# A change to a kernel

A Trainium2 kernel in raw Bass. Each change is traced through the code before it is run; then its result is given, and at the end why.

## The inputs

From the reference program:

~~~python
kernel_name = 'mk_flamingo_gated_d1_seqx_r8_3669c9'
~~~

The reference program's inputs, by name, type and shape:

~~~text
x: float32 [32, 128, 128]
ctx_1024: float32 [32, 120, 128]
mask_SxS2_ik0: int32 [128, 120]
g_xattn: float32 [1]
g_ffn: float32 [1]
L0_xattn_Wq: float32 [128, 128]
L0_xattn_bq: float32 [128]
L0_xattn_Wk: float32 [128, 128]
L0_xattn_bk: float32 [128]
L0_xattn_Wv: float32 [128, 128]
L0_xattn_bv: float32 [128]
L0_xattn_Wo: float32 [128, 128]
L0_xattn_bo: float32 [128]
L0_ffn_gate_w: float32 [128, 8]
L0_ffn_gate_b: float32 [8]
L0_ffn_w1: float32 [8, 128, 512]
L0_ffn_b1: float32 [8, 512]
L0_ffn_w2: float32 [8, 512, 128]
L0_ffn_b2: float32 [8, 128]
~~~

## The kernel

This version passes the check below. Parts that the changes do not touch are left out, as marked.

~~~python
from contextlib import ExitStack
import concourse.bass as bass
from concourse import mybir
F32 = mybir.dt.float32
F32R = mybir.dt.float32r
I32 = mybir.dt.int32
U32 = mybir.dt.uint32
ALU = mybir.AluOpType
ACT = mybir.ActivationFunctionType
AX_X = mybir.AxisListType.X
B, LQ, D = 32, 128, 128
LK = 120
NH, DK = 16, 8
NE, FF = 8, 512
NC = FF // 128
GB = 4
NG = B // GB
HG = 4
NHG = NH // HG
NP = GB * NHG
TOK = GB * LQ
KEYS = GB * LK
EPS = 1e-5
MASKED = -1e30
NR = GB * NG + 6
EXTRAS = {0: (("V", 0), ("C", 1)), 1: (("K", 1), ("PROJ", -1)),
          2: (("Z", 1), ("Q", 1)), 3: (("Z2", -1), ("GATE", -1))}
FIRST = ("C", "K", "Z", "Q", "V")
SB = (5, 1, 2)
NB = len(SB)
SB0 = [sum(SB[:b]) for b in range(NB)]
LAST = [SB0[b] + SB[b] for b in range(NB)]
TS = 256
TH = TS // 128
FULL = [(2 * n * TOK - NE * (TS - 1)) // TS for n in LAST[:-1]]
HS = 128
SINGLES = NE + 1
PAIRED = ((2 * NG * TOK + NE * (HS - 1)) // HS - SINGLES + 1) // 2
NTB = [n - b for n, b in zip(FULL + [PAIRED], [0] + FULL)] + [SINGLES]
UNIT = [TS] * NB + [HS]
NPH = len(NTB)
NTM = max(NTB)
CAP = NG * TOK
NJ = CAP // TS
ROWS = NE * CAP + NE * TS
W_B1 = FF + NC * D
W_B2 = W_B1 + NC
WROW = W_B2 + D
NW = 6
NZ = 6
ROUTE_1, ROUTE = 4, 17
R_COUNT = 10
R_POS = 13
NTAB = 13
ZW, Z_TOK, Z_EXP = D + 4, D, D + 1
NYO = 10
NDP = NYO + 6
TRASH = 2 + NDP * TS
UB = GB // 2
NU = B // UB
NYG = 6
NPT = 8
ZROW = 8 * ZW
NIT = 48
LEAD = TH + 1
OPENING = ((-2, (0, 1)), (-1, (2,)))
CA = NC // TH
PAIRS = 4
DRAIN_PAIRS = {32: 4, 33: 3, 34: 3, 35: 2, 36: 2, 37: 2}
NEVER = 10 ** 6
def tile_order():
    pairs = NTB[NB - 1]
    run = -(-pairs // ((SINGLES + 1) // 2))
    order, single = [(b, i) for b in range(NB - 1) for i in range(NTB[b])], 0
    for i in range(pairs):
        order.append((NB - 1, i))
        if i % run == run - 1:
            two = range(single, min(single + 2, SINGLES))
            order += [(NB, c) for c in two]
            single += len(two)
    return order + [(NB, c) for c in range(single, SINGLES)]
TILES = tile_order()
NT = len(TILES)
def halves(n):
    return UNIT[TILES[n][0]] // HS
HALF = [(n, r) for n in range(NT) for r in range(halves(n))]
NH2 = len(HALF)
HALF0 = [HALF.index((n, 0)) for n in range(NT)] + [NH2]
SUBS = 2 * (NH2 + TH)
def round_plan():
    subs, k, j = {}, B, 0
    while j < SUBS and k < NR:
        n = 2 * DRAIN_PAIRS.get(k, PAIRS)
        subs[k] = list(range(j, min(j + n, SUBS)))
        j, k = j + n, k + 1
    return subs
PLAN = round_plan()
OPEN = B - 1
ROUND_OF = {j: k for k, js in PLAN.items() for j in js}
PLANNED = len(ROUND_OF)
FIRST_SUB = min(PLAN, default=B)
LAST_U = min(NHG * (FIRST_SUB - 1) + 1, NHG * B - 1)
STEPS = [o[0] for o in OPENING] + list(range(SUBS // 2))
STEP = {i: m for m, i in enumerate(STEPS)}
def rows_in(i):
    if i < 0:
        return dict(OPENING)[i]
    return (i + LEAD,) if i + LEAD < NH2 else ()
def rows_out(i):
    return i - TH if i >= TH else None
def chunks(i):
    n, r = HALF[i]
    each = NC // halves(n)
    return range(r * each, (r + 1) * each)
ZT_THROUGH = [sum(1 for i in STEPS[:m + 1] if rows_in(i)) for m in range(len(STEPS))]
YO_THROUGH = [sum(1 for i in STEPS[:m + 1] if rows_out(i) is not None) for m in range(len(STEPS))]
H_THROUGH = [sum(len(chunks(i)) for i in range(a + 1)) for a in range(NH2)]
STEP_OF_ROWS = {q: m for m, i in enumerate(STEPS) for q in rows_in(i)}
def late_u(a):
    return a % 2 == 0
def in_u(n):
    return n % 2 == 1 and n <= LAST_U
def prior_t(n):
    return max([m for m in range(max(n - 3, 0), n) if in_u(m) == in_u(n)], default=-1)
def sb_of(F):
    return max(b for b in range(NB) if SB0[b] <= F)
def entries_of(k):
    G, p = divmod(k, GB)
    found = []
    for one in EXTRAS[p]:
        F = G + one[1] if one else -1
# ... lines 132 to 138 left out
def riding(F):
    return ("RANK", F) not in ENTRY
def entry_order():
    order = [(name, 0) for name in FIRST]
    for k in range(NR):
        order += [key for key in entries_of(k) if key]
    return {key: n for n, key in enumerate(order)}
ENTRY = entry_order()
def rank_with(k):
    G, p = divmod(k + 1, GB)
    return G - 2 if p == 1 and 0 <= G - 2 < NG and riding(G - 2) else None
def at(group, per_group, k):
    return group * per_group + k
def wait(eng, sem, value):
    if value > 0:
        eng.wait_ge(sem, value)
def build(nc, x, ctx, mask, g_x, g_f, wq, bq, wk, bk, wv, bv, wo, bo, gate_w, gate_b, w1, b1, w2, b2,
          ident, sel, iota, hmask, out):
    with ExitStack() as es:
        def sb(name, shape, dt=F32):
            return es.enter_context(nc.sbuf_tensor(name, shape, dt))
        def ps(name):
            return es.enter_context(nc.psum_tensor(name, [128, 512], F32))
        def sem(name):
            return es.enter_context(nc.semaphore(name))
        zs = nc.dram_tensor("zs", [ROWS, ZW], F32, kind="Internal").ap()
        res = nc.dram_tensor("res", [TRASH + 2 * B * LQ, D], F32, kind="Internal").ap()
        wpk = nc.dram_tensor("wpk", [NE, 128, WROW], F32, kind="Internal").ap()
        b2d = nc.dram_tensor("b2d", [NE, D], F32, kind="Internal").ap()
        X = sb("X", [128, B, D])
        ctx_sb = sb("ctx_sb", [LK, B, D])
        I = sb("I", [128, 128])
# ... lines 171 to 185 left out
        hm = sb("hm", [128, HG])
# ... lines 187 to 209 left out
        eps4 = sb("eps4", [128, GB])
        mhalf4 = sb("mhalf4", [128, GB])
        stat1 = sb("stat1", [128, GB, 6])
        mv1 = sb("mv1", [128, NG, GB, 2])
        rstd1 = sb("rstd1", [128, NG, 2, GB])
# ... lines 215 to 217 left out
        z1 = sb("z1", [128, GB, D])
# ... lines 219 to 221 left out
        Q = sb("Q", [128, 2, TOK])
        Kb = sb("Kb", [128, 2, HG, KEYS])
        Kt = sb("Kt", [128, KEYS])
        Vm = sb("Vm", [LK, 2, GB * HG, NHG * (32 + DK)])
        oneV = sb("oneV", [LK, NHG, 32])
        nmax = sb("nmax", [128, 4, HG])
        P = sb("P", [128, 4, HG, LK])
        PT = sb("PT", [LK, NPT, HG * LQ])
        orec = sb("orec", [128, LQ])
        OT = sb("OT", [128, 2, TOK])
# ... lines 232 to 245 left out
        CU = sb("CU", [128, B + 1, NE], F32R)
# ... lines 247 to 266 left out
        tab = sb("tab", [128, NPH, 2, NTM], I32)
        wbuf = sb("wbuf", [128, NW, WROW])
        zin = sb("zin", [128, NZ, TH, ZW])
        zT = sb("zT", [128, 2, TS])
        H = sb("H", [128, 2, NC, TS])
        yo = sb("yo", [128, NYO, TH, D])
        dpos = sb("dpos", [128, NDP, TH], U32)
        dsum = sb("dsum", [128, NDP, TH])
        own_i = sb("own_i", [128, NDP * TH], I32)
        own = sb("own", [128, NDP, TH])
        yg = sb("yg", [128, NYG, UB, 2, D])
        spare = sb("spare", [128, 1])
        Sb = [ps(f"S{g}") for g in range(NHG)]
        Tb = ps("T")
        Eb = ps("E")
        Ob = ps("O")
        Ub = ps("U")
        in_begin = sem("in_begin")
        in_id = sem("in_id")
        in_first = sem("in_first")
        in_mask = sem("in_mask")
        in_wv = sem("in_wv")
        in_const = sem("in_const")
        in_x = [sem(f"in_x{r}") for r in range(2)]
        in_ctx = [sem(f"in_ctx{r}") for r in range(3)]
# ... lines 292 to 299 left out
        const_done = sem("const_done")
        bvo_ready = sem("bvo_ready")
        e_ready = sem("e_ready")
        e_free = sem("e_free")
        s_ready = sem("s_ready")
        s_free = sem("s_free")
        ln1_step = sem("ln1_step")
        rstd1_done = sem("rstd1_done")
        z1_done = sem("z1_done")
        max_done = sem("max_done")
        t_ready = sem("t_ready")
        pt_act = sem("pt_act")
        pt_dve = sem("pt_dve")
        pv_done = sem("pv_done")
        kb_done = sem("kb_done")
        kb_first = sem("kb_first")
        o_free = sem("o_free")
        orec_done = sem("orec_done")
        xb_done = sem("xb_done")
        ln2_step = sem("ln2_step")
        rstd2_done = sem("rstd2_done")
        z2_done = sem("z2_done")
        b2p_ready = sem("b2p_ready")
        route_step = sem("route_step")
        rank_read = sem("rank_read")
        ediff_done = sem("ediff_done")
        pw_step = sem("pw_step")
        table_step = sem("table_step")
        tot_read = sem("tot_read")
# ... lines 329 to 344 left out
        N_FIRST = 16 * 5
        N_CONST = 16 * 9
        N_WPK = 16 * (NE + 3)
        X_PARTS = ((GB, 2 * GB), (2 * GB, B))
        C_PARTS = ((0, GB), (GB, 2 * GB), (2 * GB, B))
        def group_x(G):
            return X[:, G * GB:(G + 1) * GB, :]
        def batch_x(G, i):
            return X[:, G * GB + i, :]
        def bank(*key):
            return Sb[ENTRY[key]] if ENTRY[key] < NHG else Eb
        def ranked(eng, F):
            if riding(F):
                eng.wait_ge(rank_read, sum(1 for f in range(F + 1) if riding(f)))
            else:
                freed(eng, "RANK", F)
        def ready(eng, *key):
            eng.wait_ge(e_ready, ENTRY[key] + 1)
        def freed(eng, *key):
            eng.wait_ge(e_free, ENTRY[key] + 1)
        def copied(eng, n):
            if n >= 0 and n % NHG >= 2:
                eng.wait_ge(pt_act, 2 * (n // NHG) + n % NHG - 1)
            elif n >= 0:
                eng.wait_ge(pt_dve, 2 * (n // NHG) + n % NHG + 1)
        def t_bank(n):
            return Ub if in_u(n) else Tb
        def u_bank(a):
            return Tb if late_u(a) else Ub
        def y_bank(m):
            return Sb[m % 2]
        def sent(r, n):
            return 16 * sum(halves(m) for m in range(r, n, NYO))
        def stored(eng):
            for r in range(NYO):
                wait(eng, y_out[r], sent(r, NT))
        def table_ready(eng, ph):
            eng.wait_ge(table_step, NTAB * (ph + 1))
        def zt_part(q):
            return zT[:, q // 2 % 2, q % 2 * HS:q % 2 * HS + HS]
        def h_part(q):
            return slice(q % 2 * HS, q % 2 * HS + HS)
        def unit_x(u):
            return X[:, u * UB:(u + 1) * UB, :]
# ... lines 389 to 421 left out
            def load_w(n):
                ph, i = TILES[n]
                wait(sp, yo_done, HALF0[max(n - NW + 1, 0)])
                if i == 0:
                    table_ready(sp, ph)
                e = sp.value_load(tab[0:1, ph, 1, i:i + 1], min_val=0, max_val=NE - 1)
                sp.dma_start(wbuf[:, n % NW, :], wpk[bass.ds(e, 1)].squeeze(0)).then_inc(w_in[n % NW], 16)
            def load_z(n):
                ph, i = TILES[n]
                if i == 0:
                    table_ready(sp, ph)
                    for q in range(2):
                        sp.wait_ge(scat[q], 16 * 2 * GB * ((LAST[min(ph, NB - 1)] + 1 - q) // 2))
                if n >= NZ:
                    sp.wait_ge(zt_done, ZT_THROUGH[STEP_OF_ROWS[HALF0[n - NZ + 1] - 1]])
                row = sp.value_load(tab[0:1, ph, 0, i:i + 1], min_val=0, max_val=ROWS - UNIT[ph])
                sp.dma_start(zin[:, n % NZ, 0:halves(n), :], zs[bass.ds(row, UNIT[ph])].rearrange("(h p) d -> p h d", p=128)
                             ).then_inc(z_in[n % NZ], 16)
            def load_results(u):
                if u >= NYG:
                    sp.wait_ge(comb_done, u - NYG + 1)
                sp.dma_start(yg[:, u % NYG, :, :, :].rearrange("p i k d -> p (i k) d"),
                             res[TRASH:].rearrange("(p c) d -> p c d", p=LQ)[:, 2 * UB * u:2 * UB * (u + 1), :]
                             ).then_inc(yg_in[u % NYG], 16)
            def result(u):
                sp.wait_ge(comb_done, u + 1)
                sp.dma_start(out[u * UB:(u + 1) * UB].rearrange("b q d -> q b d"), unit_x(u)).then_inc(out_done, 16)
# ... lines 449 to 468 left out
        def _(pe):
            mm = nc.tensor.matmul
            def entry(*key):
                if ENTRY[key] >= len(FIRST):
                    pe.wait_ge(e_free, ENTRY[key])
                return bank(*key)
            def z_entry(G):
                a = entry("Z", G)
                pe.wait_ge(z1_done, G + 1)
                for i in range(GB):
                    last = nc.tensor.transpose(a[:, i * LQ:(i + 1) * LQ], z1[:, i, :], I[:])
                last.then_inc(e_ready, 1)
            def c_entry(G):
                a = entry("C", G)
                pe.wait_ge(in_ctx[min(G, 2)], 16)
                for i in range(GB):
                    last = nc.tensor.transpose(a[:, i * LK:(i + 1) * LK], ctx_sb[:, G * GB + i, :], I[0:LK, 0:LK])
                last.then_inc(e_ready, 1)
            def k_entry(G):
                a = entry("K", G)
                freed(pe, "C", G)
                mm(a[:, 0:KEYS], wk_sb[:].rearrange("p g r -> p (g r)"), cT[:], start=True, stop=True).then_inc(e_ready, 1)
            def q_entry(G):
                a = entry("Q", G)
                freed(pe, "Z", G)
                mm(a[:], wq_sb[:].rearrange("p g r -> p (g r)"), z1T[:], start=True, stop=True).then_inc(e_ready, 1)
            def v_entry(G):
                a = entry("V", G)
                freed(pe, "C", G)
                for i in range(GB):
                    last = mm(a[0:LK, i * D:(i + 1) * D], cT[:, i * LK:(i + 1) * LK], wv_sb[:], start=True, stop=True)
                last.then_inc(e_ready, 1)
            def add_mask(n):
                if n < NHG:
                    freed(pe, FIRST[n], 0)
                else:
                    pe.wait_ge(s_free, n - NHG + 1)
                mm(Sb[n % NHG][:, 0:HG * LK].rearrange("p (j k) -> p j k", j=HG), I_r[:],
                   mb_r[:].unsqueeze(1).broadcast_to((128, HG, LK)), start=True, stop=False)
            def scores(k):
                G, i = divmod(k, GB)
                if i == 0:
                    freed(pe, "Q", G)
                    pe.wait_ge(kb_done, G + 1)
                    pe.wait_ge(kb_first, 1)
                for g in range(NHG):
                    r = slice(32 * g, 32 * g + 32)
                    mm(Sb[g][:, 0:HG * LK].rearrange("p (j k) -> p j k", j=HG), Q[r, G % 2, i * LQ:(i + 1) * LQ],
                       Kb[r, G % 2, :, i * LK:(i + 1) * LK], start=False, stop=True,
                       tile_position=(32 * g, 0)).then_inc(s_ready, 1)
            def transposes(n):
                pe.wait_ge(s_free, n + 1)
                copied(pe, prior_t(n))
                for j in range(HG):
                    last = nc.tensor.transpose(t_bank(n)[0:LK, j * LQ:(j + 1) * LQ], P[:, n % 4, j, :], I[:])
                last.then_inc(t_ready, 1)
# ... lines 525 to 536 left out
            def sums(k):
                for g in range(NHG):
                    for j in range(HG):
                        last = mm(Ob[32 * j:32 * j + 32, LQ:2 * LQ], oneV[:, g, :],
                                  PT[:, (NHG * k + g) % NPT, j * LQ:(j + 1) * LQ],
                                  start=(g == 0), stop=(g == NHG - 1), tile_position=(0, 32 * j))
                F = rank_with(k)
                if F is not None:
                    last = ranks(F, Ob[:, 2 * LQ:512])
                last.then_inc(pv_done, 1)
            def proj_entry(G):
                a = entry("PROJ", G)
                pe.wait_ge(o_free, at(G, GB, GB) + 1)
                for i in range(GB):
                    last = mm(a[:, i * D:(i + 1) * D], OT[:, G % 2, i * LQ:(i + 1) * LQ], wo_sb[:], start=True, stop=True)
                last.then_inc(e_ready, 1)
            def z2_entry(F):
                a = entry("Z2", F)
                pe.wait_ge(z2_done, F + 1)
                for i in range(GB):
                    last = nc.tensor.transpose(a[:, i * LQ:(i + 1) * LQ], z2[:, F % 2, i, 0:D], I[:])
                last.then_inc(e_ready, 1)
            def gate_entry(F):
                a = entry("GATE", F)
                freed(pe, "Z2", F)
                for i in range(GB):
                    last = mm(a[:, i * NE:(i + 1) * NE], z2T[:, i * LQ:(i + 1) * LQ], wg_sb[:], start=True, stop=True)
                last.then_inc(e_ready, 1)
            def ranks(F, a):
                c0 = F * GB
                pe.wait_ge(route_step, at(F, ROUTE, R_COUNT))
                mm(a[:, 0:GB * NE], tri[:], Mh[:].rearrange("p i e -> p (i e)"), start=True, stop=False)
                last = mm(a[:, 0:GB * NE], ones[:], CU[:, c0:c0 + GB, :].rearrange("p i e -> p (i e)"), start=False,
                          stop=True)
                if F + 1 in LAST:
                    last = mm(a[:, GB * NE:(GB + 1) * NE], ones[:], CU[:, c0 + GB, :], start=True, stop=True)
                return last
            def rank_entry(F):
                a = entry("RANK", F)
                ranks(F, a).then_inc(e_ready, 1)
# ... lines 577 to 594 left out
            def y_step(i):
                m = STEP[i]
                y = y_bank(m)
                if m >= 2:
                    wait(pe, yo_done, YO_THROUGH[m - 2])
                    wait(pe, zt_done, ZT_THROUGH[m - 2])
                else:
                    pe.wait_ge(s_free, NHG * (B - 1) + m + 1)
                q = rows_out(i)
                if q is not None:
                    n = HALF[q][0]
                    pe.wait_ge(h_done, H_THROUGH[HALF0[n + 1] - 1])
                    for c in range(NC):
                        last = mm(y[:, 2 * 128:3 * 128], H[:, q // 2 % 2, c, h_part(q)],
                                  wbuf[:, n % NW, FF + c * D:FF + (c + 1) * D], start=(c == 0), stop=(c == NC - 1))
                for q in rows_in(i):
                    n, h = HALF[q]
                    c0 = 3 if i != OPENING[0][0] else 2 + q % 2
                    pe.wait_ge(z_in[n % NZ], 16 * (n // NZ + 1))
                    last = nc.tensor.transpose(y[:, c0 * 128:(c0 + 1) * 128], zin[:, n % NZ, h, 0:D], I[:])
                last.then_inc(y_ready, 1)
            def pair(keys):
                for j in keys:
                    i, q = divmod(j, 2)
                    if q == 1:
                        y_step(i)
                    elif i < NH2:
                        first_product(i)
            def round_(k):
                ks = PLAN.get(k, [])
                old, new = 0 <= k - 1 < B, k + 1 < B
                first, second = entries_of(k)
                if first:
                    entries[first[0]](first[1])
                if old:
                    values(k - 1)
                    sums(k - 1)
                for g in range(NHG):
                    pair(ks[2 * g:2 * g + 2])
                    if new:
                        add_mask(NHG * (k + 1) + g)
                    if k < B:
                        transposes(NHG * k + g)
                    if g == 1 and second:
                        entries[second[0]](second[1])
                if k == 0:
                    pe.wait_ge(prep_dve, 16)
                    pe.wait_ge(b2t_done, 1)
                    mm(Ob[:, 0:D], bvb[:], wo_sb[:], start=True, stop=True).then_inc(bvo_ready, 1)
                if new:
                    scores(k + 1)
                if k == OPEN:
                    for i, _ in OPENING:
                        y_step(i)
            pe.wait_ge(in_id, 16)
            c_entry(0)
            pe.wait_ge(in_first, N_FIRST)
            k_entry(0)
            z_entry(0)
            pe.wait_ge(prep_dve, 5)
            add_mask(0)
            add_mask(1)
            q_entry(0)
            add_mask(2)
            add_mask(3)
            scores(0)
            pe.wait_ge(in_wv, 16)
            v_entry(0)
            pe.wait_ge(in_const, N_CONST)
            nc.tensor.transpose(Ob[0:NE, D:2 * D], b2_sb[:], I[:]).then_inc(b2p_ready, 1)
            for k in range(NR):
# ... lines 666 to 668 left out
        def _(act):
            def exps(n):
                act.wait_ge(max_done, n + 1)
                wait(act, t_ready, n - 3)
                a = Sb[n % NHG]
                for j in range(HG):
                    ins = nc.scalar.activation(P[:, n % 4, j, :], a[:, j * LK:(j + 1) * LK], ACT.Exp,
                                               bias=nmax[:, n % 4, j:j + 1])
                ins.then_inc(s_free, 1)
            def copy_pt(n):
                act.wait_ge(t_ready, n + 1)
                wait(act, pv_done, n // NHG - 1)
                nc.scalar.copy(PT[:, n % NPT, :], t_bank(n)[0:LK, :]).then_inc(pt_act, 1)
            def evict(name, G):
                key = (name, G)
                a = bank(*key)
                if name == "Z":
                    ready(act, *key)
                    nc.scalar.copy(z1T[:], a[:]).then_inc(e_free, 1)
                elif name == "V":
                    ready(act, *key)
                    if G == 0:
                        act.wait_ge(const_done, 3)
                    nc.scalar.copy(Vm[:, G % 2, :, :].rearrange("p b (g c) -> p (b g) c", g=NHG)[:, :, 0:DK],
                                   a[0:LK, :].rearrange("p (h d) -> p h d", d=DK)).then_inc(e_free, 1)
                elif name == "C":
                    ready(act, *key)
                    nc.scalar.copy(cT[:], a[:, 0:KEYS]).then_inc(e_free, 1)
                elif name == "K":
                    ready(act, *key)
                    wait(act, kb_done, G)
                    nc.scalar.activation(Kt[:], a[:, 0:KEYS], ACT.Identity, bias=bkn[:, 0:1]).then_inc(e_free, 1)
                elif name == "Z2":
                    ready(act, *key)
                    nc.scalar.copy(z2T[:], a[:]).then_inc(e_free, 1)
                elif name == "Q":
                    ready(act, *key)
                    nc.scalar.activation(Q[:, G % 2, :], a[:], ACT.Identity, bias=bqn[:, 0:1]).then_inc(e_free, 1)
            def hidden(a):
                n = HALF[a][0]
                act.wait_ge(u_ready, a + 1)
                q = (HALF0[n + 1] - 1 if halves(n) == TH else a) - 2 * TH
                if q >= 0:
                    act.wait_ge(y_ready, STEP[q + TH] + 1)
                w = halves(n) * HS
                for c, h in enumerate(chunks(a)):
                    half = H[:, a // 2 % 2, h, :] if halves(n) == TH else H[:, a // 2 % 2, h, h_part(a)]
                    nc.scalar.activation(half, u_bank(a)[:, c * w:(c + 1) * w], ACT.Relu,
                                         bias=wbuf[:, n % NW, W_B1 + h:W_B1 + h + 1]).then_inc(h_done, 1)
            def pair(keys):
                for j in keys:
                    if j % 2 == 0 and j // 2 < NH2:
                        hidden(j // 2)
            def round_(k):
                ks = PLAN.get(k, [])
                G, p = divmod(k, GB)
                first, second = entries_of(k)
                if k < B:
                    exps(NHG * k)
                pair(ks[0:1])
                if k < B:
                    exps(NHG * k + 1)
                if first:
                    evict(*first)
                if k == 0:
                    evict("V", 0)
                    act.wait_ge(in_const, N_CONST)
                    nc.scalar.activation(tx[:], gx[:], ACT.Tanh).then_inc(tanh_done, 1)
                    nc.scalar.activation(tf[:], gf[:], ACT.Tanh).then_inc(tanh_done, 1)
                    act.wait_ge(b2p_ready, 1)
                    nc.scalar.copy(b2t[:], Ob[0:NE, D:2 * D]).then_inc(b2t_done, 1)
                if k < B:
                    exps(NHG * k + 2)
                pair(ks[2:3])
                if k < B:
                    exps(NHG * k + 3)
                if second:
                    evict(*second)
                pair(ks[4:5])
                if k < B:
                    copy_pt(NHG * k + 2)
                    copy_pt(NHG * k + 3)
                pair(ks[6:7])
                if p == 0 and 0 <= G - 2 < NG:
                    act.wait_ge(route_step, at(G - 2, ROUTE, ROUTE_1))
                    nc.scalar.activation(ediff[:], diff[:], ACT.Exp).then_inc(ediff_done, 1)
            evict("C", 0)
            act.wait_ge(prep_dve, 3)
            evict("K", 0)
            evict("Z", 0)
            evict("Q", 0)
            for k in range(NR):
                round_(k)
            pair(range(PLANNED, SUBS))
            for u in range(NU):
                act.wait_ge(yg_in[u % NYG], 16 * (u // NYG + 1))
                for i in range(u * UB, (u + 1) * UB):
                    G, r = divmod(i, GB)
                    second = yg[:, u % NYG, i % UB, 1, :]
                    ins = nc.scalar.activation(second, second, ACT.Copy, scale=pw[:, G, 1, r:r + 1])
                ins.then_inc(weighed, 1)
        @block.gpsimd
        def _(pool):
            def rstd(mv, r, done, G):
                nc.gpsimd.tensor_tensor(r[:, 0, :], mv[:, :, 1], eps4[:], ALU.add).then_inc(done, 1)
                pool.wait_ge(done, at(G, 2, 1))
                nc.gpsimd.tensor_tensor(r[:, 1, :], r[:, 0, :], mhalf4[:], ALU.pow).then_inc(done, 1)
            def normalise(dst, G, mv, r, done, r_done, batches=range(GB)):
                pool.wait_ge(r_done, at(G, 2, 2))
                for i in batches:
                    ins = nc.gpsimd.tensor_scalar(dst[:, i, :], batch_x(G, i), mv[:, i, 0:1], r[:, 1, i:i + 1],
                                                  ALU.subtract, ALU.mult)
                if batches[-1] == GB - 1:
                    ins.then_inc(done, 1)
            def masked_keys(G, heads):
                if heads[0] == 0:
                    freed(pool, "K", G)
                    if G >= 2:
                        pool.wait_ge(s_ready, NP * (G - 1))
                for j in heads:
                    ins = nc.gpsimd.tensor_scalar(Kb[:, G % 2, j, :], Kt[:], hm[:, j:j + 1], None, ALU.mult)
                if heads[-1] == HG - 1:
                    ins.then_inc(kb_done, 1)
            def residual_base(G):
                if G >= 1:
                    freed(pool, "PROJ", G - 1)
                nc.gpsimd.tensor_tensor(xb[:], group_x(G), bo_sb[:].unsqueeze(1).broadcast_to((128, GB, D)),
                                        ALU.add).then_inc(xb_done, 1)
            def behind_sums(k):
                if 1 <= k <= B:
                    pool.wait_ge(pv_done, k)
            def scatter(F, part, parts):
                if part == 0:
                    if F == 0:
                        pool.wait_ge(zs_clear, 16)
                    pool.wait_ge(z2_done, F + 1)
                    pool.wait_ge(route_step, at(F, ROUTE, R_POS))
                for i in range(GB):
                    for k in range(2):
# ... lines 808 to 812 left out
            def scatter_out(i):
                q = rows_out(i)
                if q is None:
                    return
                n, h = HALF[q]
                pool.wait_ge(yo_done, q + 1)
                nc.gpsimd.indirect_dma_start(
                    out=res, out_offset=bass.IndirectOffsetOnAxis(ap=dpos[:, n % NDP, h:h + 1], axis=0),
                    in_=yo[:, n % NYO, h, :], in_offset=None).then_inc(y_out[n % NYO], 16)
            def half(F, n):
                if 0 <= F < NG - 1:
                    scatter(F, n, 2 * GB)
            def queries(G, batches):
                if 2 <= G < NG:
                    normalise(z1, G, mv1[:, G], rstd1[:, G], z1_done, rstd1_done, batches)
            def keys(G, j):
                if G < NG:
                    masked_keys(G, (j,))
            def rows(F):
                if 0 <= F < NG:
                    pool.wait_ge(ln2_step, at(F, 2, 2))
                    rstd(mv2[:], rstd2[:], rstd2_done, F)
                    if F >= 2:
                        pool.wait_ge(scat[F % 2], 16 * 2 * GB * (F // 2))
                    normalise(z2[:, F % 2, :, 0:D], F, mv2[:], rstd2[:], z2_done, rstd2_done)
            def round_(k):
                G, p = divmod(k, GB)
                if p == 0 and k < B:
                    if G >= 1:
                        ready(pool, "Z", G)
                    queries(G + 1, (0, 1))
                    behind_sums(k)
                    half(G - 3, 2)
                    queries(G + 1, (2,))
                    half(G - 3, 3)
                    queries(G + 1, (3,))
                    half(G - 3, 4)
                elif p == 1 and k < B:
                    behind_sums(k)
                    half(G - 3, 5)
                    keys(G + 1, 0)
                    half(G - 3, 6)
                    keys(G + 1, 1)
                    half(G - 3, 7)
                elif p == 2 and k < B:
                    rows(G - 1)
                    keys(G + 1, 2)
                elif p == 3 and k < B:
                    keys(G + 1, 3)
                    behind_sums(k)
                    half(G - 2, 0)
                    residual_base(G)
                    half(G - 2, 1)
                    if G + 2 < NG:
                        pool.wait_ge(ln1_step, at(G + 2, 2, 2))
                        rstd(mv1[:, G + 2], rstd1[:, G + 2], rstd1_done, G + 2)
                else:
                    if k == B:
                        behind_sums(k)
                        for n in range(2, 2 * GB):
                            half(G - 3, n)
                    elif k == B + 1:
                        rows(G - 1)
                    elif k == B + 2:
                        for n in range(2 * GB):
                            half(G - 2, n)
                    elif k == B + 5:
                        for part in range(GB):
                            scatter(G - 2, part, GB)
                for j in PLAN.get(k - 1, []) + (PLAN[k] if k == NR - 1 else []):
                    if j % 2:
                        scatter_out(j // 2)
            nc.gpsimd.memset(eps4[:], EPS)
            nc.gpsimd.memset(mhalf4[:], -0.5)
            nc.gpsimd.iota(it_i[:], pattern=[[1, NIT]], base=0, channel_multiplier=0).then_inc(prep_pool, 1)
            nc.gpsimd.iota(tri_i[:], pattern=[[1, 128]], base=0, channel_multiplier=-1).then_inc(prep_pool, 1)
            nc.gpsimd.iota(tok_i[:], pattern=[[2, B]], base=TRASH, channel_multiplier=2 * B)
            nc.gpsimd.iota(own_i[:], pattern=[[128, NDP * TH]], base=2, channel_multiplier=1).then_inc(prep_pool, 1)
            nc.gpsimd.memset(zero[:], 0.0).then_inc(prep_pool, 1)
            nc.gpsimd.memset(CU[:, 0, :].bitcast(F32), 0.0)
            nc.gpsimd.memset(z2[:, :, :, D:ZW], 0.0)
            nc.gpsimd.memset(oneV[:], 0.0).then_inc(const_done, 1)
            pool.wait_ge(const_done, 1)
            for g in range(NHG):
                nc.gpsimd.memset(oneV[:, g, DK * g:DK * g + DK], 1.0)
            pool.wait_ge(ln1_step, at(0, 2, 2))
            rstd(mv1[:, 0], rstd1[:, 0], rstd1_done, 0)
            nc.gpsimd.memset(Vm[:, 0, :, :], 0.0).then_inc(const_done, 1)
            freed(pool, "K", 0)
            nc.gpsimd.tensor_scalar(Kb[:, 0, 0, :], Kt[:], hm[:, 0:1], None, ALU.mult).then_inc(kb_done, 1)
            nc.gpsimd.memset(Vm[:, 1, :, :], 0.0).then_inc(const_done, 1)
            pool.wait_ge(ln1_step, at(1, 2, 2))
            rstd(mv1[:, 1], rstd1[:, 1], rstd1_done, 1)
            ready(pool, "Z", 0)
            normalise(z1, 1, mv1[:, 1], rstd1[:, 1], z1_done, rstd1_done)
            pool.wait_ge(prep_dve, 16)
            pool.wait_ge(o_free, 1)
            for k in range(NR):
                round_(k)
            for j in range(PLANNED, SUBS):
                if j % 2:
                    scatter_out(j // 2)
        @block.vector
        def _(dve):
            v = nc.vector
            def apart():
                v.memset(spare[0:1, :], 0.0)
            def stats(stat, mv, G, step):
                wait(dve, step, at(G, 2, 0))
                for i in range(GB):
                    ins = v.bn_stats(stat[:, i, :], batch_x(G, i))
                ins.then_inc(step, 1)
                dve.wait_ge(step, at(G, 2, 1))
                apart()
                for i in range(GB):
                    ins = v.bn_aggr(mv[:, i, :], stat[:, i, :])
                ins.then_inc(step, 1)
            def row_max(n):
                dve.wait_ge(s_ready, n + 1)
                if n >= 4:
                    dve.wait_ge(s_free, n - 3)
                v.tensor_reduce(nmax[:, n % 4, :], Sb[n % NHG][:, 0:HG * LK].rearrange("p (j k) -> p j k", j=HG),
                                AX_X, ALU.max, negate=True).then_inc(max_done, 1)
            def copy_pt(n):
                dve.wait_ge(t_ready, n + 1)
                wait(dve, pv_done, n // NHG - 1)
                v.tensor_copy(PT[:, n % NPT, :], t_bank(n)[0:LK, :]).then_inc(pt_dve, 1)
            def slots(F, a):
                ins = v.tensor_tensor(pe8[:], a[:, 0:GB * NE].rearrange("p (i e) -> p i e", i=GB),
                                      ebase[:].unsqueeze(1).broadcast_to((128, GB, NE)), ALU.add)
                if F + 1 in LAST:
                    ins = v.tensor_scalar(tot[:], a[:, GB * NE:(GB + 1) * NE],
                                          float(-HS if F + 1 == NG else 1 - TS), None, ALU.add)
                return ins
            def unload(k):
# ... lines 948 to 950 left out
                F = rank_with(k)
# ... lines 952 to 954 left out
                if i == 0 and G >= 2:
                    ready(dve, "PROJ", G - 2)
                v.tensor_tensor(OT[:, G % 2, i * LQ:(i + 1) * LQ], Ob[:, 0:LQ], orec[:], ALU.mult).then_inc(o_free, 1)
            def residual(G):
                ready(dve, "PROJ", G)
                dve.wait_ge(xb_done, G + 1)
                v.tensor_tensor(group_x(G), bank("PROJ", G)[:].rearrange("p (i d) -> p i d", i=GB), xb[:],
                                ALU.add).then_inc(e_free, 1)
            def route(F, part):
                count = [(0, 0, ROUTE_1, R_COUNT, R_COUNT, R_POS)[part]]
                def then(ins, needed=True):
                    count[0] += 1
                    ins.then_inc(route_step, 1)
                    if needed:
                        dve.wait_ge(route_step, at(F, ROUTE, count[0]))
                if part == 0:
                    ready(dve, "GATE", F)
                    v.tensor_tensor(gs[:], bank("GATE", F)[:, 0:GB * NE].rearrange("p (i e) -> p i e", i=GB),
                                    bg_sb[:].unsqueeze(1).broadcast_to((128, GB, NE)),
                                    ALU.add).then_inc(e_free, 1)
                elif part == 1:
                    freed(dve, "GATE", F)
                    apart()
                    for i in range(GB):
                        ins = v.max(top[:, i, :], gs[:, i, :])
                    then(ins)
                    apart()
                    for i in range(GB):
                        ins = v.max_index(idx[:, i, :], top[:, i, :], gs[:, i, :])
                    then(ins)
                    then(v.tensor_tensor(diff[:], top[:, :, 1], top[:, :, 0], ALU.subtract), False)
                    then(v.tensor_copy(idxf[:], idx[:, :, 0:2]))
                    assert count[0] == ROUTE_1
                elif part == 2:
                    dve.wait_ge(route_step, at(F, ROUTE, ROUTE_1))
                    c0 = F * GB
                    for k in range(2):
                        ins = v.tensor_tensor(hot[:, F, k, :, :], iota_sb[:].unsqueeze(1).broadcast_to((128, GB, NE)),
                                              idxf[:, :, k].unsqueeze(2).broadcast_to((128, GB, NE)), ALU.is_equal)
                    then(ins)
                    then(v.tensor_tensor(Mh[:], hot[:, F, 0, :, :], hot[:, F, 1, :, :], ALU.add))
                    for i in range(GB):
                        then(v.tensor_tensor(CU[:, c0 + i + 1, :], CU[:, c0 + i, :].bitcast(F32),
                                             Mh[:, i, :].bitcast(F32), ALU.add))
                    assert count[0] == R_COUNT
                elif part == 3:
                    ready(dve, "RANK", F)
                    slots(F, bank("RANK", F)).then_inc(e_free, 1)
                elif part == 4:
                    ranked(dve, F)
                    then(v.tensor_tensor(pm[:], hot[:, F, :, :, :], pe8[:].unsqueeze(1).broadcast_to((128, 2, GB, NE)), ALU.mult))
                    then(v.tensor_reduce(posf[:, F, :, :], pm[:], AX_X, ALU.add))
                    dve.wait_ge(z2_done, F + 1)
                    v.tensor_copy(z2[:, F % 2, :, Z_TOK], tokf[:, F * GB:(F + 1) * GB])
                    v.tensor_copy(z2[:, F % 2, :, Z_EXP], idxf[:, :, 0])
                    then(v.tensor_copy(posu[:, F, :, :], posf[:, F, :, :]), False)
                    assert count[0] == R_POS
                else:
                    dve.wait_ge(ediff_done, F + 1)
                    then(v.tensor_scalar(esum[:], ediff[:], 1.0, None, ALU.add))
                    then(v.reciprocal(prec[:], esum[:]))
                    then(v.tensor_scalar(pw[:, F, 0, :], prec[:], tf[:, 0:1], None, ALU.mult))
                    then(v.tensor_tensor(pw[:, F, 1, :], pw[:, F, 0, :], ediff[:], ALU.mult), False)
                    assert count[0] == ROUTE
            def table(b, part):
                nt = NTB[b]
                count = [(0, 5, 9)[part]]
                def then(ins, needed=True):
                    count[0] += 1
                    ins.then_inc(table_step, 1)
                    if needed:
                        dve.wait_ge(table_step, NTAB * b + count[0])
                if part == 0:
# ... lines 1028 to 1034 left out
                    else:
                        v.scalar_tensor_tensor(odd8[:], all8[:], float(TS), tot[:], ALU.mult, ALU.subtract).then_inc(tot_read, 1)
                        dve.wait_ge(tot_read, NB + 1)
                        v.tensor_scalar(odd8[:], odd8[:], float(HS), None, ALU.is_lt).then_inc(tot_read, 1)
# ... lines 1039 to 1063 left out
                        def kept(ins, n):
                            ins.then_inc(used_step, 1)
                            dve.wait_ge(used_step, 4 * b + n)
# ... lines 1067 to 1074 left out
            def y_step(i):
                m = STEP[i]
                y = y_bank(m)
                dve.wait_ge(y_ready, m + 1)
                rows = rows_in(i)
                if rows:
                    n, h = HALF[rows[-1]]
                    hs = halves(n)
                    if rows[0] == HALF0[n]:
                        b, c = TILES[n]
                        v.scalar_tensor_tensor(dsum[:, n % NDP, 0:hs], zin[:, n % NZ, 0:hs, Z_EXP], exf[:, b, c:c + 1],
                                               zin[:, n % NZ, 0:hs, Z_TOK], ALU.not_equal, ALU.add).then_inc(dsum_done, 1)
                    if h == hs - 1:
                        dve.wait_ge(dsum_done, n + 1)
                        v.tensor_tensor(dpos[:, n % NDP, 0:hs], dsum[:, n % NDP, 0:hs], own[:, n % NDP, 0:hs], ALU.max)
                    if rows[0] >= 2 * TH:
                        dve.wait_ge(u_ready, HALF0[HALF[rows[-1] - 2 * TH][0] + 1])
                    if len(rows) == 2:
                        ins = v.tensor_copy(zT[:, rows[0] // 2 % 2, :], y[:, 2 * 128:4 * 128])
                    else:
                        ins = v.tensor_copy(zt_part(rows[0]), y[:, 3 * 128:4 * 128])
                    ins.then_inc(zt_done, 1)
                q = rows_out(i)
                if q is not None:
                    n, h = HALF[q]
                    wait(dve, y_out[n % NYO], sent(n % NYO, n))
                    v.tensor_tensor(yo[:, n % NYO, h, :], y[:, 2 * 128:3 * 128], wbuf[:, n % NW, W_B2:WROW],
                                    ALU.add).then_inc(yo_done, 1)
            def step(keys):
                for j in keys:
                    if j % 2:
                        y_step(j // 2)
            def combine(u):
                for i in range(u * UB, (u + 1) * UB):
                    G, r = divmod(i, GB)
                    dve.wait_ge(yg_in[u % NYG], 16 * (u // NYG + 1))
                    v.scalar_tensor_tensor(batch_x(G, r), yg[:, u % NYG, i % UB, 0, :], pw[:, G, 0, r:r + 1], batch_x(G, r),
                                           ALU.mult, ALU.add).then_inc(comb_first, 1)
                dve.wait_ge(comb_first, UB * (u + 1))
                dve.wait_ge(weighed, u + 1)
                v.tensor_tensor(unit_x(u), unit_x(u), yg[:, u % NYG, :, 1, :], ALU.add).then_inc(comb_done, 1)
            done = [0]
            def made(ins, needed=True):
                done[0] += 1
                ins.then_inc(prep_dve, 1)
                if needed:
                    dve.wait_ge(prep_dve, done[0])
            def round_(k):
# ... lines 1123 to 1141 left out
                if k == 0:
                    dve.wait_ge(bvo_ready, 1)
                    v.scalar_tensor_tensor(bo_sb[:], Ob[:, 0:D], mtmp[:, 3:4], bo_sb[:], ALU.mult, ALU.add).then_inc(o_free, 1)
                    dve.wait_ge(in_x[0], 16)
                    stats(stat1, mv1[:, 1], 1, ln1_step)
# ... lines 1147 to 1174 left out
                    table(sb_of(G - 2), 2)
                if k + 2 < NG:
                    if k == 0:
                        dve.wait_ge(in_x[1], 16)
                    stats(stat1, mv1[:, k + 2], k + 2, ln1_step)
                if p == 3 and 0 <= G - 1 < NG:
                    route(G - 1, 1)
                if k == OPEN:
                    for i, _ in OPENING:
                        y_step(i)
            taken = {"PROJ": residual,
                     "GATE": lambda F: route(F, 0), "RANK": lambda F: route(F, 3)}
            dve.wait_ge(in_begin, 16)
            isq = 1.0 / float(DK) ** 0.5
            stats(stat1, mv1[:, 0], 0, ln1_step)
            dve.wait_ge(in_id, 16)
            made(v.tensor_copy(I_r[:], I[:]), False)
            dve.wait_ge(in_first, N_FIRST)
            made(v.tensor_scalar(wq_sb[:], wq_sb[:], isq, None, ALU.mult), False)
            for g in range(NHG):
                r = slice(32 * g, 32 * g + 32)
                v.tensor_scalar(bqn[r, :], bq_raw[r, g:g + 1], isq, None, ALU.mult)
                ins = v.tensor_copy(bkn[r, :], bk_raw[r, g:g + 1])
            made(ins)
            dve.wait_ge(rstd1_done, 2)
            for i in range(GB):
                ins = v.tensor_scalar(z1[:, i, :], batch_x(0, i), mv1[:, 0, i, 0:1], rstd1[:, 0, 1, i:i + 1], ALU.subtract, ALU.mult)
            ins.then_inc(z1_done, 1)
            dve.wait_ge(in_mask, 16)
            made(v.tensor_scalar(mbias[:], mask_i[:], 0.0, MASKED, ALU.is_equal, ALU.mult))
            made(v.tensor_copy(mb_r[:], mbias[:]), False)
            freed(dve, "K", 0)
            for j in range(1, HG):
                ins = v.tensor_scalar(Kb[:, 0, j, :], Kt[:], hm[:, j:j + 1], None, ALU.mult)
            ins.then_inc(kb_first, 1)
            made(v.tensor_reduce(mtmp[:, 0:1], mbias[:], AX_X, ALU.max))
            made(v.tensor_scalar(mtmp[:, 1:2], mtmp[:, 0:1], 0.0, None, ALU.is_equal))
            made(v.reciprocal(mtmp[:, 2:3], mtmp[:, 1:2]))
            made(v.tensor_tensor(mtmp[:, 3:4], mtmp[:, 1:2], mtmp[:, 2:3], ALU.mult), False)
            dve.wait_ge(prep_pool, 4)
            v.memset(one_f[:], 1.0)
            v.tensor_copy(tokf[:], tok_i[:])
            v.tensor_copy(own[:].rearrange("p n h -> p (n h)"), own_i[:])
            made(v.tensor_copy(it[:], it_i[:]))
            made(v.tensor_copy(ones[:], one_f[:]), False)
            made(v.tensor_scalar(tri[:], tri_i[:], 0.0, None, ALU.is_gt), False)
            v.memset(first[:], 1.0)
            v.memset(used[:], 0.0)
            v.tensor_scalar(ebase[:], it[:, 0:NE], float(CAP), float(TS), ALU.mult, ALU.add)
            v.tensor_scalar(jt[:], it[:, 0:NJ], float(TS), None, ALU.mult)
            made(v.tensor_tensor(upto[:], it[:, 0:NE].unsqueeze(1).broadcast_to((128, NE, NE)),
                                 it[:, 0:NE].unsqueeze(2).broadcast_to((128, NE, NE)), ALU.is_le))
            dve.wait_ge(const_done, 3)
            for k in range(NR):
                round_(k)
            for j in range(PLANNED, SUBS):
                step([j])
                if j % 2 and j // 2 - PLANNED // 2 < 3:
                    table(NB, j // 2 - PLANNED // 2)
            for u in range(NU):
                combine(u)
def kernel(x, ctx_1024, mask_SxS2_ik0, g_xattn, g_ffn, L0_xattn_Wq, L0_xattn_bq, L0_xattn_Wk, L0_xattn_bk,
           L0_xattn_Wv, L0_xattn_bv, L0_xattn_Wo, L0_xattn_bo, L0_ffn_gate_w, L0_ffn_gate_b, L0_ffn_w1,
           L0_ffn_b1, L0_ffn_w2, L0_ffn_b2):
    import numpy as np
# ... lines 1240 to 1243 left out
    def stacked(w):
        return np.ascontiguousarray(np.transpose(np.asarray(w)[rows], (2, 0, 1)))
    def stacked_bias(b):
        return np.ascontiguousarray(np.asarray(b)[rows].T)
# ... lines 1248 to 1267 left out
    for name, v in arrays.items():
        named[f"in_{name}"] = v
        args.append(nc.dram_tensor(f"in_{name}", v.shape, mybir.dt.from_np(v.dtype), kind="ExternalInput").ap())
    out = nc.dram_tensor("out_0", (B, LQ, D), F32, kind="ExternalOutput").ap()
# ... lines 1272 to 1275 left out
~~~

## The check

Each version is built for the chip and then run in the instruction-level simulator with its race detector on. The run must end, and the outputs must be finite and agree with the reference within bounds. A version can fail by a data race, a semaphore race, a deadlock, NaN or inf, wrong values, a read of memory that it has not written, or a refusal by the build. The simulator fills memory that was never written with NaN and refuses most reads of bytes that still belong to an earlier tile.

## Change 1, to the kernel above

~~~diff
--- before.py
+++ after.py
@@ -25,7 +25,7 @@
 NR = GB * NG + 6
 EXTRAS = {0: (("V", 0), ("C", 1)), 1: (("K", 1), ("PROJ", -1)),
           2: (("Z", 1), ("Q", 1)), 3: (("Z2", -1), ("GATE", -1))}
-FIRST = ("C", "K", "Z", "Q", "V")
+FIRST = ("C", "Z", "K", "Q", "V")
 SB = (5, 1, 2)
 NB = len(SB)
 SB0 = [sum(SB[:b]) for b in range(NB)]
@@ -60,6 +60,7 @@
 NU = B // UB
 NYG = 6
 NPT = 8
+WARM = 4
 ZROW = 8 * ZW
 NIT = 48
 LEAD = TH + 1
@@ -276,6 +277,7 @@
         own = sb("own", [128, NDP, TH])
         yg = sb("yg", [128, NYG, UB, 2, D])
         spare = sb("spare", [128, 1])
+        warm = sb("warm", [128, 512])
         Sb = [ps(f"S{g}") for g in range(NHG)]
         Tb = ps("T")
         Eb = ps("E")
@@ -313,6 +315,7 @@
         pv_done = sem("pv_done")
         kb_done = sem("kb_done")
         kb_first = sem("kb_first")
+        warm_set = sem("warm_set")
         o_free = sem("o_free")
         orec_done = sem("orec_done")
         xb_done = sem("xb_done")
@@ -646,11 +649,14 @@
                 if k == OPEN:
                     for i, _ in OPENING:
                         y_step(i)
+            pe.wait_ge(warm_set, 1)
+            for n in range(WARM):
+                mm(Tb[:], warm[:, 0:128], warm[:], start=True, stop=True)
             pe.wait_ge(in_id, 16)
             c_entry(0)
+            z_entry(0)
             pe.wait_ge(in_first, N_FIRST)
             k_entry(0)
-            z_entry(0)
             pe.wait_ge(prep_dve, 5)
             add_mask(0)
             add_mask(1)
@@ -687,8 +693,8 @@
                     nc.scalar.copy(z1T[:], a[:]).then_inc(e_free, 1)
                 elif name == "V":
                     ready(act, *key)
-                    if G == 0:
-                        act.wait_ge(const_done, 3)
+                    if G < 2:
+                        act.wait_ge(const_done, 2 + G)
                     nc.scalar.copy(Vm[:, G % 2, :, :].rearrange("p b (g c) -> p (b g) c", g=NHG)[:, :, 0:DK],
                                    a[0:LK, :].rearrange("p (h d) -> p h d", d=DK)).then_inc(e_free, 1)
                 elif name == "C":
@@ -753,9 +759,11 @@
                     act.wait_ge(route_step, at(G - 2, ROUTE, ROUTE_1))
                     nc.scalar.activation(ediff[:], diff[:], ACT.Exp).then_inc(ediff_done, 1)
             evict("C", 0)
+            evict("Z", 0)
             act.wait_ge(prep_dve, 3)
             evict("K", 0)
-            evict("Z", 0)
+            act.wait_ge(e_free, ENTRY["K", 0] + 1)
+            nc.scalar.activation(Kb[:, 0, HG - 1, :], Kt[:], ACT.Copy, scale=hm[:, HG - 1:HG]).then_inc(kb_first, 1)
             evict("Q", 0)
             for k in range(NR):
                 round_(k)
@@ -884,22 +892,21 @@
                         scatter_out(j // 2)
             nc.gpsimd.memset(eps4[:], EPS)
             nc.gpsimd.memset(mhalf4[:], -0.5)
+            nc.gpsimd.memset(oneV[:], 0.0).then_inc(const_done, 1)
+            pool.wait_ge(const_done, 1)
+            for g in range(NHG):
+                nc.gpsimd.memset(oneV[:, g, DK * g:DK * g + DK], 1.0)
+            nc.gpsimd.memset(Vm[:, 0, :, :], 0.0).then_inc(const_done, 1)
             nc.gpsimd.iota(it_i[:], pattern=[[1, NIT]], base=0, channel_multiplier=0).then_inc(prep_pool, 1)
             nc.gpsimd.iota(tri_i[:], pattern=[[1, 128]], base=0, channel_multiplier=-1).then_inc(prep_pool, 1)
             nc.gpsimd.iota(tok_i[:], pattern=[[2, B]], base=TRASH, channel_multiplier=2 * B)
             nc.gpsimd.iota(own_i[:], pattern=[[128, NDP * TH]], base=2, channel_multiplier=1).then_inc(prep_pool, 1)
+            pool.wait_ge(ln1_step, at(0, 2, 2))
+            rstd(mv1[:, 0], rstd1[:, 0], rstd1_done, 0)
             nc.gpsimd.memset(zero[:], 0.0).then_inc(prep_pool, 1)
             nc.gpsimd.memset(CU[:, 0, :].bitcast(F32), 0.0)
             nc.gpsimd.memset(z2[:, :, :, D:ZW], 0.0)
-            nc.gpsimd.memset(oneV[:], 0.0).then_inc(const_done, 1)
-            pool.wait_ge(const_done, 1)
-            for g in range(NHG):
-                nc.gpsimd.memset(oneV[:, g, DK * g:DK * g + DK], 1.0)
-            pool.wait_ge(ln1_step, at(0, 2, 2))
-            rstd(mv1[:, 0], rstd1[:, 0], rstd1_done, 0)
-            nc.gpsimd.memset(Vm[:, 0, :, :], 0.0).then_inc(const_done, 1)
-            freed(pool, "K", 0)
-            nc.gpsimd.tensor_scalar(Kb[:, 0, 0, :], Kt[:], hm[:, 0:1], None, ALU.mult).then_inc(kb_done, 1)
+            pool.wait_ge(kb_done, 1)
             nc.gpsimd.memset(Vm[:, 1, :, :], 0.0).then_inc(const_done, 1)
             pool.wait_ge(ln1_step, at(1, 2, 2))
             rstd(mv1[:, 1], rstd1[:, 1], rstd1_done, 1)
@@ -1184,11 +1191,16 @@
                         y_step(i)
             taken = {"PROJ": residual,
                      "GATE": lambda F: route(F, 0), "RANK": lambda F: route(F, 3)}
+            v.memset(warm[:], 0.0).then_inc(warm_set, 1)
             dve.wait_ge(in_begin, 16)
             isq = 1.0 / float(DK) ** 0.5
             stats(stat1, mv1[:, 0], 0, ln1_step)
             dve.wait_ge(in_id, 16)
             made(v.tensor_copy(I_r[:], I[:]), False)
+            dve.wait_ge(rstd1_done, 2)
+            for i in range(GB):
+                ins = v.tensor_scalar(z1[:, i, :], batch_x(0, i), mv1[:, 0, i, 0:1], rstd1[:, 0, 1, i:i + 1], ALU.subtract, ALU.mult)
+            ins.then_inc(z1_done, 1)
             dve.wait_ge(in_first, N_FIRST)
             made(v.tensor_scalar(wq_sb[:], wq_sb[:], isq, None, ALU.mult), False)
             for g in range(NHG):
@@ -1196,17 +1208,13 @@
                 v.tensor_scalar(bqn[r, :], bq_raw[r, g:g + 1], isq, None, ALU.mult)
                 ins = v.tensor_copy(bkn[r, :], bk_raw[r, g:g + 1])
             made(ins)
-            dve.wait_ge(rstd1_done, 2)
-            for i in range(GB):
-                ins = v.tensor_scalar(z1[:, i, :], batch_x(0, i), mv1[:, 0, i, 0:1], rstd1[:, 0, 1, i:i + 1], ALU.subtract, ALU.mult)
-            ins.then_inc(z1_done, 1)
             dve.wait_ge(in_mask, 16)
             made(v.tensor_scalar(mbias[:], mask_i[:], 0.0, MASKED, ALU.is_equal, ALU.mult))
             made(v.tensor_copy(mb_r[:], mbias[:]), False)
             freed(dve, "K", 0)
-            for j in range(1, HG):
+            for j in range(HG - 1):
                 ins = v.tensor_scalar(Kb[:, 0, j, :], Kt[:], hm[:, j:j + 1], None, ALU.mult)
-            ins.then_inc(kb_first, 1)
+            ins.then_inc(kb_done, 1)
             made(v.tensor_reduce(mtmp[:, 0:1], mbias[:], AX_X, ALU.max))
             made(v.tensor_scalar(mtmp[:, 1:2], mtmp[:, 0:1], 0.0, None, ALU.is_equal))
             made(v.reciprocal(mtmp[:, 2:3], mtmp[:, 1:2]))
@@ -1224,7 +1232,7 @@
             v.tensor_scalar(jt[:], it[:, 0:NJ], float(TS), None, ALU.mult)
             made(v.tensor_tensor(upto[:], it[:, 0:NE].unsqueeze(1).broadcast_to((128, NE, NE)),
                                  it[:, 0:NE].unsqueeze(2).broadcast_to((128, NE, NE)), ALU.is_le))
-            dve.wait_ge(const_done, 3)
+            dve.wait_ge(const_done, 1)
             for k in range(NR):
                 round_(k)
             for j in range(PLANNED, SUBS):
~~~

### Trace

1. The hunks in order.
   - `FIRST` swaps Z and K, so `ENTRY` and the first banks change.
   - `WARM = 4`, SBUF tile `warm` [128, 512] F32 and semaphore `warm_set` are new.
   - PE waits on `warm_set`, runs four matmuls into `Tb`, and issues `z_entry(0)` before the `in_first` wait.
   - ACT: V waits `const_done` 2 + G for G < 2. The opening order becomes C, Z, K, head 3 of `Kb`, Q.
   - Pool: the `oneV` and `Vm[:, 0]` memsets move first, the first `rstd` comes before `zero`, and its `Kb` head 0 and `freed(pool, "K", 0)` go. A `kb_done` wait is added.
   - DVE: adds the `warm` memset, moves z1 earlier, handles `Kb` heads 0 to 2 with `kb_done`, and waits `const_done` 1 instead of 3.
   - Partly left out: entries_of, first_product, kernel, round_, scatter, table, unload, values.

2. Entry numbers. `ENTRY` is now C=0, Z=1, K=2, Q=3, V=4, with banks Sb[0], Sb[1], Sb[2], Sb[3], Eb. PE issues C, Z, K, Q, V, so `e_ready` counts 1 to 5 in that order. ACT evicts C, Z, K, Q, then V in round 0, so `e_free` counts 1 to 5 likewise. Both sides match the numbering, so each value has one meaning.

3. Could a mask land in a bank not yet evicted? `add_mask(0)` waits `e_free` 1, `add_mask(1)` waits for Z (2), `add_mask(2)` for K (3), `add_mask(3)` for Q (4). These are exactly the banks Sb[0] to Sb[3]. `q_entry` writes Sb[3] before mask 3, and `add_mask(2)` comes after it while ACT can still evict K. No two engines share a bank here.

4. Is there an opening cycle?
   - DVE runs `stats`, giving `ln1_step` 2.
   - Pool gets there after `const_done` 1, which is its own, and gives `rstd1_done` 2.
   - DVE writes z1 and increments `z1_done`. PE transposes Z and ACT evicts it.
   - DVE goes on through `in_first` to `prep_dve` 3 and 5. PE's K needs only `in_first` and C freed.
   - ACT's K needs `prep_dve` 3, then DVE's `freed(dve, "K", 0)` passes at `e_free` 3.

   DVE waits on ACT only there, after both `made` calls for the mask, so `prep_dve` 5 has already been posted. The chain ends.

5. The moved z1 block. It reads `mv1[:, 0]` from `bn_aggr` and `rstd1[:, 0, 1]`. Pool reads `mv1` after `ln1_step` 2 and posts `rstd1_done` 2, so DVE's wait orders both, the `mv1` result included. `z_entry` waits for `z1_done` 1 and `in_id` precedes it. Pool later overwrites z1 for G=1 after `ready(pool, "Z", 0)`, now `e_ready` 2, which is the Z transposes' own increment.

6. Warm matmuls. Does each operand have a writer? `v.memset(warm[:], 0.0).then_inc(warm_set, 1)` covers all 512 columns, and PE waits for 1. Operands are F32 [128, 128] and [128, 512]; the output is one 2 KiB bank, the limit in the Trainium skill's PSUM page. The next user of `Tb` is PE's `transposes(0)`, since `in_u(0)` is false. PE matmuls complete in program order by the Trainium skill's TensorE page. No reader touches `Tb` before `t_ready` 1. The tile adds 2048 bytes per partition; the large visible tiles come to about 172 kB against 208 KiB, but the hidden declarations prevent a full total, and the growth is small.

7. The split of `Kb[:, 0]`. DVE writes j = 0, 1, 2 and increments `kb_done` to 1. ACT writes j = 3 and increments `kb_first` to 1. All four heads are covered once. `scores(0)` waits for both. ACT reads `Kt` after waiting for its own `e_free` 3, so a same-engine read after write is fenced. `hm` is read with a `[128,1]` scale; ACT has passed `prep_dve` 3, posted after DVE's `in_first`, and also follows K's product. Pool formerly read `hm` behind K being freed, a point ACT now shares. Copy with a pointer scale is a form already used for `pw`.

8. Who else meets `kb_done`? Increment 1 comes from DVE; increment 2 comes from Pool's `masked_keys(1)`. Could Pool's arrive first and satisfy the wait for 1? `pool.wait_ge(kb_done, 1)` stands before all of Pool's rounds, so the order is fixed. `evict("K", 1)` waits for 1 before overwriting `Kt`, covering DVE's reads. ACT's own read precedes on its FIFO, and `kb_first` also leads through scores and `max_done` back to ACT. Pool's G=2 write of `Kb[:, 0]` waits `s_ready` 16, after the scores of G=0.

9. The `const_done` counts: 1 is zeros in `oneV`, 2 is `Vm[:, 0]`, 3 is `Vm[:, 1]`. V of G=0 waits 2, V of G=1 waits 3. The ones in `oneV` lie between 1 and 2 on Pool. Is PE's read in `sums(0)` behind them? ACT's V eviction waits 2. The V-side wait of `values` is left out, but `entry` for C of G=1 has ENTRY 5 and waits `e_free` 5 in round 0, before `sums(0)` in round 1. That closes `oneV` from printed lines.

10. DVE's weaker wait, 3 to 1. What did the old wait protect? `CU[:, 0]` and the z2 padding are now zeroed after increments 1 and 2. DVE first reads `CU[:, 0]` in `route(0, 2)`, behind `route_step` 4, hence behind GATE 0, Z2 0 and `z2_done` 1. Pool posts `z2_done` in `rows(0)`, after `const_done` 3 and both memsets. `z2[..., Z_TOK]` is written by DVE after `z2_done` too. The wait was redundant for these, and DVE touches no `Vm` in the printed lines.

11. Pool neighbours. `eps4` and `mhalf4` are read by `rstd` behind `pool.wait_ge(const_done, 1)`, whose increment follows both memsets. `prep_pool` still counts it_i, tri_i, own_i, zero; `tok_i` precedes 3. DVE waits 4 much later than its `ln1_step` 2, which `zero` now needs. The DMA that uses `zero` is left out; only a queue holding `in_begin` behind `prep_pool` 4 could stall, and no printed line shows that.

12. Later rounds. The number of `made` calls is unchanged, so `prep_dve` 16 keeps its meaning. `stats(..., 1)` in round 0 waits `bvo_ready`, which needs PE, `prep_dve` 16 and `b2t_done`. None of these needs Pool beyond `const_done` 2 and `prep_pool` 4, both before its wait for `ln1_step` 4.

13. Weighing. No fault was found. The riskiest new access is DVE's use of `CU[:, 0]` after the weakened wait, closed by `pool.wait_ge(const_done...)`-independent ordering through `pe.wait_ge(z2_done, F + 1)`. Next is ACT's write of `Kb` head 3, closed by `pe.wait_ge(kb_first, 1)`. What remains is the unseen DMA order around `zero`. The forecast is a pass.

Verdict before the run: it passes the check (chance of passing: 87 in 100).

### Result

The version passed the check.

## Why change 1 passed

A near version failed with a data race:

~~~text
RaceCondition: Single-core race (core 0)
READ(eps4) without proper synchronization with prior op WRITE(eps4) which is Pool instruction #5, but this READ is only synchronized with Pool instructions through #4.
Prior Instruction I-6489 :  PL Memset out=[dt.float32@eps4_set:[[4, 128], [1, 4]]] mode=Const constant=925353388 
Current Instruction I-6498 :  PL TensorTensor wait:S[ln1_step]>=2 out=[dt.float32@rstd1_set:[[64, 128], [1, 4]]] in=[dt.float32@mv1_set+1:[[64, 128], [2, 4]], dt.float32@eps4_set:[[4, 128], [1, 4]]] op=AluOpType.add  update:S[rstd1_done]++1
~~~

From that version to this one:

~~~diff
--- before.py
+++ after.py
@@ -894,4 +894,7 @@
             nc.gpsimd.memset(mhalf4[:], -0.5)
             nc.gpsimd.memset(oneV[:], 0.0).then_inc(const_done, 1)
+            pool.wait_ge(const_done, 1)
+            for g in range(NHG):
+                nc.gpsimd.memset(oneV[:, g, DK * g:DK * g + DK], 1.0)
             nc.gpsimd.memset(Vm[:, 0, :, :], 0.0).then_inc(const_done, 1)
             nc.gpsimd.iota(it_i[:], pattern=[[1, NIT]], base=0, channel_multiplier=0).then_inc(prep_pool, 1)
@@ -904,7 +907,4 @@
             nc.gpsimd.memset(CU[:, 0, :].bitcast(F32), 0.0)
             nc.gpsimd.memset(z2[:, :, :, D:ZW], 0.0)
-            pool.wait_ge(const_done, 1)
-            for g in range(NHG):
-                nc.gpsimd.memset(oneV[:, g, DK * g:DK * g + DK], 1.0)
             pool.wait_ge(kb_done, 1)
             nc.gpsimd.memset(Vm[:, 1, :, :], 0.0).then_inc(const_done, 1)
~~~

The place that could most easily break is Pool's first `rstd`. Its `ALU.add` reads `eps4`, which Pool itself fills with `nc.gpsimd.memset(eps4[:], EPS)`. The message supplies the rule that decides: a Pool read must be synchronized with the earlier Pool write, and program order does not count.

In this version `pool.wait_ge(const_done, 1)` stands before `rstd(mv1[:, 0], rstd1[:, 0], rstd1_done, 0)`. The increment it waits for sits on the `oneV` memset, behind the memsets of `eps4` and `mhalf4`, so it covers both. The kernel before the change also had this wait ahead of that `rstd`.

The near version moved `rstd` up but left the wait below it. The only wait on the reading instruction was `ln1_step`>=2, which comes from DVE. I-6498 therefore read `eps4` against the memset I-6489, and the message names exactly this pair. `mhalf4` was still covered there, since the `pow` waits for `rstd1_done` from the preceding add.

On a chip this is not run. Both operands span 128 partitions from the same start, so each Q7 core reads only what it wrote itself. Harm there is unlikely, and the pass says nothing about it.

The trace in hindsight. The forecast was right. Step 11 decided it: "`eps4` and `mhalf4` are read by `rstd` behind `pool.wait_ge(const_done, 1)`".

Step 4 is false in "PE's K needs only `in_first` and C freed". On PE's queue `z_entry(0)` now comes first, so K also stands behind `z1_done` 1. No cycle results, because z1 on DVE waits only for `rstd1_done` 2 and earlier inputs.

Step 9 says "from printed lines", but the place of C for G=1 rests on the left-out `entries_of`. A printed route exists: the `bvb` product waits for `prep_dve` 16, behind DVE's `prep_pool` 4. Step 12 also leans on left-out rounds. The pass settles, for the simulator, the doubts about the `zero` DMA and the space total.

To carry over. When Pool setup instructions are reordered, check that every Pool read of a Pool-written constant still has, between that write and the read, an explicit Pool drain or a wait that follows from an increment on that write or on a later Pool compute instruction. A wait that appears to serve another buffer, here `oneV`, may be the one that covers it.
